# A change to a kernel

A Trainium2 kernel in raw Bass. Each change is traced through the code before it is run; then its result is given, and at the end why.

## The inputs

The reference program's inputs, by name, type and shape:

~~~text
x: float32 [32, 128, 128]
ctx_1024: float32 [32, 128, 128]
L0_attn_wq: float32 [16, 128, 8]
L0_attn_bq: float32 [16, 1, 8]
L0_attn_wk: float32 [16, 128, 8]
L0_attn_bk: float32 [16, 1, 8]
L0_attn_wv: float32 [16, 128, 8]
L0_attn_bv: float32 [16, 1, 8]
L0_attn_wo: float32 [128, 128]
L0_attn_bo: float32 [128]
L0_xattn_Wk: float32 [8, 8]
L0_xattn_Wq: float32 [8, 8]
L0_xattn_Wv: float32 [8, 8]
L0_xattn_Wo: float32 [128, 128]
L0_ffn_W1: float32 [512, 128]
L0_ffn_b1: float32 [512]
L0_ffn_W2: float32 [128, 512]
L0_ffn_b2: float32 [128]
~~~

## The kernel

This version passes the check below. Parts that the changes do not touch are left out, as marked.

~~~python
from contextlib import ExitStack
import concourse.bass as bass
from concourse import mybir
F32 = mybir.dt.float32
F16 = mybir.dt.float16
BF16 = mybir.dt.bfloat16
# ... lines 7 to 17 stand in the diff
SCALE = float(E) ** -0.5
EPS = 1e-5
# ... lines 20 to 25 stand in the diff
MROW = 256.0
# ... lines 27 to 33 stand in the diff
NCH = B * S // CH
NU = NCH * NHC
NG = B // 4
RNG, TOP, SC, INV, ZR, ZU, ZP, LO, HI, OUT, ROUT, EOUT = range(12)
# ... lines 38 to 40 left out
INT_ORDER = [u for c in range(NCH) for u in sorted(range(c * NHC, (c + 1) * NHC), key=lambda u: u not in DVE_ALONE)]
STACKS_READY = (2, 17)
MASKS_READY = 3
# ... lines 44 to 49 stand in the diff
        self.kind = "S" if k in KEYS_S else "C"
        self.J, self.rep, self.k = J, rep, k
        keys = KEYS_S if self.kind == "S" else KEYS_C
        self.i = keys.index(k)
        self.pair, self.half = divmod(self.i, 2)
        if rep == 0:
            self.n = self.i
        elif rep == BODIES:
            self.n = 8 * BODIES - 4 + self.i
        else:
            self.n = J * 8 + (k - 4)
        self.m = (J * 4 + self.i) if self.kind == "S" else (J * 4 + (self.i - 4))
        self.batch = self.m
        self.par = k % 2
        if rep == 0 or rep == BODIES:
            self.n2 = self.n // 2
        else:
            self.n2 = J * 4 + (k // 2 - 2)
# ... lines 68 to 73 stand in the diff
    while k >= SLOTS:
        J, rep, k = J + 1, rep + 1, k - SLOTS
    return J, rep, k
def task(J, rep, k):
    J, rep, k = place(J, rep, k)
    kinds = range(0, BODIES) if k in KEYS_S else range(1, BODIES + 1)
    return Task(J, rep, k) if rep in kinds else None
def task_before(J, rep, k):
    for back in range(0, 2 * SLOTS):
        t = task(J, rep, k - back)
        if t is not None:
            return t
    return None
def event(J, rep, k, offset):
    for p in range(2):
        at = 4 * p + offset
        if at % SLOTS == k:
            return p, J + (1 - at // SLOTS), rep + (1 - at // SLOTS)
    return None
def has_s(rep):
    return 0 <= rep < BODIES
def has_c(rep):
    return 1 <= rep <= BODIES
def over_slots(eng, slot):
    for J in range(-1, FIRST):
# ... lines 99 to 103 left out
    for J in range(LAST, BODIES + 1):
# ... lines 105 to 108 left out
def decoder_layer(nc, xT, xN, cT, cN, wq, wk, wv, bq, bk, bv, woT_u, bo, Wk, Wq, Wv, woT_x,
                  w1T, b1, w2T, b2, out):
    with ExitStack() as ctx:
        def sb(name, shape, dt=F32):
            return ctx.enter_context(nc.sbuf_tensor(name, shape, dt))
        def sem(name):
            return ctx.enter_context(nc.semaphore(name))
        ident, ident_b = sb("ident", [128, 128]), sb("ident_b", [128, 128], BF16)
# ... lines 117 to 121 left out
        wo_self, wo_cross, wo_raw = sb("wo_self", [128, D]), sb("wo_cross", [128, D]), sb("wo_raw", [128, D])
        bo_wide, bias_self = sb("bo_wide", [128, D]), sb("bias_self", [128, D])
# ... lines 124 to 126 left out
        zero_col, zero_all = sb("zero_col", [128, 1]), sb("zero_all", [128, D // 2])
        eps_col, magic_col, unmagic_col = sb("eps_col", [128, 1]), sb("magic_col", [128, 1]), sb("unmagic_col", [128, 1])
# ... lines 129 to 137 left out
        xN_in = [sb(f"xN_in{p}", [128, 2, D]) for p in range(2)]
        cN_in = [sb(f"cN_in{p}", [128, 2, D]) for p in range(2)]
        x_bias = [sb(f"x_bias{p}", [128, 2, D]) for p in range(2)]
        q_full, k_full, ck_full = sb("q_full", [128, PAIR]), sb("k_full", [128, PAIR]), sb("ck_full", [128, PAIR])
        cq_full = [sb(f"cq_full{p}", [128, PAIR]) for p in range(2)]
        parts = {n: sb(f"parts_{n}", [128, 2, PAIR], F16) for n in NAMES}
        words = HQ * PAIR // 2
        stack = {n: [arena_h[:, (2 * i + p) * words:(2 * i + p + 1) * words].bitcast(F16)
                     .rearrange("r (a t) -> r a t", a=HQ) for p in range(2)] for i, n in enumerate(NAMES)}
        x1_all = arena_q[:, 0:B * D].rearrange("p (b d) -> p b d", b=B)
        v_aug = [arena_q[:, B * D + k * 512:B * D + (k + 1) * 512].rearrange("p (h c) -> p h c", h=H)
# ... lines 149 to 164 stand in the diff
        x_magic = [sb(f"x_magic{i}", [128, CH]) for i in range(2)]
        x_int = [sb(f"x_int{i}", [128, CH], BF16) for i in range(2)]
        ext, ext_all = [sb(f"ext{i}", [128, 2]) for i in range(2)], [sb(f"ext_all{i}", [128, 2]) for i in range(2)]
# ... lines 168 to 171 left out
        o_ln, o_raw = [sb(f"o_ln{i}", [128, 8]) for i in range(2)], [sb(f"o_raw{i}", [128, 8]) for i in range(2)]
        o_newt = [sb(f"o_newt{i}", [128, 4, 8]) for i in range(2)]
        ident_out = sb("ident_out", [128, 128])
# ... lines 175 to 182 stand in the diff
        ps_o = bank(7)
        s_w = {n: sem(f"{n}_landed") for n in ("w_self", "w_cross", "w_ffn")}
        s_x = [sem(f"x_landed{p}") for p in range(2)]
        s_c = [sem(f"ctx_landed{p}") for p in range(2)]
        s_stack = {n: [sem(f"stack_{n}{p}_landed") for p in range(2)] for n in NAMES}
        s_maxrow = [sem(f"max_row_landed{i}") for i in range(2)]
        s_x1 = [sem(f"x1_stored{i}") for i in range(2)]
        s_out = [sem(f"out_stored{i}") for i in range(4)]
        pool_setup, dve_setup, pe_setup = sem("pool_setup"), sem("dve_setup"), sem("pe_setup")
        pool_step, dve_step = sem("pool_step"), sem("dve_step")
        p1, p2, pv = sem("scores_done"), sem("shifted_done"), sem("pv_done")
        mt, tu, ta, oo, tx = (sem("max_turned"), sem("u_turned"), sem("att_turned"), sem("o_done"),
                              sem("x1_turned"))
# ... lines 196 to 204 stand in the diff
        xb, vc, mm = sem("x_bias_done"), sem("v_ctx_done"), sem("min_max_done")
        f_ext, f_all = sem("extremes_done"), sem("extremes_shared")
        f_xm, f_xi, f_xt, f_xo = (sem("x_magic_done"), sem("x_int_done"), sem("x_int_turned"), sem("xqT_done"))
        f_h, f_g, f_mx = sem("ffn1_done"), sem("gelu_done"), sem("h_extreme_done")
        f_hm, f_hd, f_hi = sem("h_magic_act"), sem("h_magic_dve"), sem("h_int_done")
        f_b, f_id, f_y = sem("x2_bias_done"), sem("ident_out_done"), sem("ffn2_done")
        f_bs, f_ag, f_ln, f_rx, f_nw = (sem("o_stats_done"), sem("o_mean_var_done"), sem("o_ln_done"),
                                        sem("o_raw_done"), sem("o_newton_step"))
        f_za, f_zd = sem("o_normalised_act"), sem("o_normalised_dve")
        block = ctx.enter_context(nc.Block())
        def s_pairs(J, p):
            return J * 2 + p
        def c_pairs(J, p):
            return J * 2 + (p - 2)
        def s_last(J, rep, p):
            return Task(J, rep, KEYS_S[2 * p + 1])
        def c_last(J, rep, p):
# ... lines 222 to 229 stand in the diff
            return tile.rearrange("p (h e) -> p e h", h=H)
        def heads(tile):
            return tile.rearrange("p (b i j) c -> p b i j c", b=2, i=2)
        def by_group(tile):
            return tile.rearrange("p (e g a) -> p g e a", g=GROUPS, a=HQ)
        def in_groups(tile):
            return tile.rearrange("p (g e a) -> p g e a", g=GROUPS, a=HQ)
        def row(tile, t):
            return tile[:, bass.ds(t.batch, 1), :].rearrange("p b d -> p (b d)")
        @block.sync
        def _(sp):
            def ahead(count):
                return count if isinstance(count, int) else sp.to_reg(count)
# ... lines 243 to 274 left out
            def slot(J, rep, k):
# ... lines 276 to 287 left out
                if e and has_s(e[2]):
                    p, Jt, r = e
                    split = ahead(s_pairs(Jt, p) + 1)
# ... lines 291 to 297 stand in the diff
                for offset, name, which in ((5, "ck", K_PARTS), (6, "cq", Q_PARTS)):
                    e = event(J, rep, k, offset)
                    if e and has_c(e[2]):
                        p, Jt, r = e
                        split = ahead(c_pairs(Jt, p) + 1)
# ... lines 303 to 309 stand in the diff
                if t is not None and t.kind == "S":
                    kept = row(x1_all, t)
                    sp.wait_ge(xn, t.n + 1)
                    sp.dma_start(kept, x_new[t.par][:, :]).then_inc(s_x1[t.par], 16)
            over_slots(sp, slot)
            for g in range(NG):
                if g < NG - 1:
                    sp.wait_ge(f_za, g + 1)
# ... lines 318 to 323 left out
        def _(pool):
            step = [0]
            def own(ins):
                step[0] += 1
                ins.then_inc(pool_step, 1)
# ... lines 329 to 333 left out
            own(pool.affine_select(out=head_mask[:, :, :], in_=head_mask[:, :, :], compare_op=ALU.is_ge, fill=0.0,
                                   base=0, pattern=[[-E, H], [0, E]], channel_multiplier=1))
# ... lines 336 to 344 stand in the diff
            pool.memset(unmagic_col[:, :], -MAGIC)
            own(pool.memset(arena_q[:, B * D:], 0.0))
            for v in v_aug:
                for b in range(2):
                    for i in range(2):
                        last = pool.memset(heads(v)[:, b, i, :, 16 * i + E:16 * i + 16], 1.0)
# ... lines 351 to 357 left out
            def parts_free(name, p, Jt, r):
                self_ = name[0] == "s"
                if p == 1 or r > (0 if self_ else 1):
                    at = Jt if p == 1 else Jt - 1
                    pool.wait_ge(s_stack[name][1 - p], (at + 1 if self_ else at) * (16 * NTERM))
            def slot(J, rep, k):
                if rep == -1 and k == SLOTS - 1:
                    pool.wait_ge(dve_setup, W_READY)
                    pool.partition_all_reduce(w_abs_all[:, :], w_abs[:, :], 128, RMAX).then_inc(f_all, 1)
                    for name, value in (("ck", MROW), ("cq", 0.0)):
# ... lines 368 to 373 stand in the diff
                    c = s_pairs(Jt, p)
                    for i, (name, full) in enumerate((("sq", q_full), ("sk", k_full))):
# ... lines 376 to 389 stand in the diff
                    c = c_pairs(Jt, p)
                    pool.wait_ge(eck, c + 1)
                    parts_free("ck", p, Jt, r)
                    split("ck", ck_full[:, :], c)
# ... lines 394 to 414 stand in the diff
                pool.tensor_tensor(t, t, b2_wide[:, :].unsqueeze(1).broadcast_to([128, 8, D]),
                                   ALU.add).then_inc(f_b, 1)
            pool.wait_ge(f_ext, 2)
            pool.partition_all_reduce(ext_all[0][:, :], ext[0][:, :], 128, RMAX).then_inc(f_all, 1)
# ... lines 419 to 421 left out
            pool.wait_ge(f_ext, 4)
            pool.partition_all_reduce(ext_all[1][:, :], ext[1][:, :], 128, RMAX).then_inc(f_all, 1)
        @block.scalar
        def _(act):
            act.preload_act_table_set("natural_log_exp_and_others")
            for dst, src in ((bv_sb, bv), (wo_self, woT_u), (bo_wide, bo.partition_broadcast(128)), (wq_sb, wq),
                             (wk_sb, wk), (wv_sb, wv)):
                act.dma_start(dst[:, :], src).then_inc(s_w["w_self"], 16)
            for dst, src in ((bq_sb, bq), (bk_sb, bk)):
                for g in range(GROUPS):
                    act.dma_start(dst[GROUP_ROWS * g:GROUP_ROWS * g + GROUP_ROWS, :],
                                  src.rearrange("(e g a) o -> g e (a o)", g=GROUPS, a=HQ)[g]).then_inc(s_w["w_self"], 16)
            act.wait_ge(s_w["w_self"], 16 * W_SELF)
            act.wait_ge(pool_setup, 1)
            def slot(J, rep, k):
# ... lines 437 to 468 stand in the diff
                    c = s_pairs(Jt, p)
                    for i, (full, bias, name) in enumerate(((q_full, bq_sb, "sq"), (k_full, bk_sb, "sk"))):
                        act.wait_ge(pqk, c * 2 + (i + 1))
                        if r > 0 or p > 0:
                            act.wait_ge(split_done[name], c)
                        act.activation(full[:, :], ps_o[:, i * PAIR:(i + 1) * PAIR], ACT.Identity,
                                       bias=bias[:, :]).then_inc(eqk, 1)
                e = event(J, rep, k, 2)
                if e and has_s(e[2]):
# ... lines 478 to 484 stand in the diff
                        for i in range(2):
                            last = act.copy(v[:, :, i, :, 16 * i:16 * i + E], o[:, :, i, :, :])
                    last.then_inc(evv, 1)
                e = event(J, rep, k, 3)
                if e and has_c(e[2]):
                    p, Jt, r = e
                    c = c_pairs(Jt, p)
                    act.wait_ge(pck, c + 1)
# ... lines 493 to 513 stand in the diff
                if c >= 2:
                    act.wait_ge(f_xi, c - 1)
                act.activation(x_magic[c % 2][:, :], x2_all[:, c * 8:(c + 1) * 8, :].rearrange("p b d -> p (b d)"),
                               ACT.Identity, bias=magic_col[:, :], scale=qs[0][:, INV:INV + 1]).then_inc(f_xm, 1)
            def xqT_out(c):
                act.wait_ge(f_xt, c + 1)
                act.copy(xqT[:, c * CH:(c + 1) * CH], bank(c % 2).bitcast(BF16)).then_inc(f_xo, 1)
# ... lines 521 to 568 left out
        def _(dve):
# ... lines 570 to 605 left out
            def quantise_weights():
                dve.wait_ge(f_all, 1)
                own_setup(dve.tensor_scalar(w_scale[:, :], w_abs_all[:, :], 1.0 / 127.0, 1e-8, ALU.mult, ALU.max))
                own_setup(dve.reciprocal(w_inv[:, :], w_scale[:, :]))
                for j, (w, q) in enumerate(((w1_sb, w1_q), (w2_sb, w2_q))):
# ... lines 611 to 665 stand in the diff
                            dve.wait_ge(tx, x.m - 1)
# ... lines 667 to 695 stand in the diff
                step[0] += 1
                ins.then_inc(dve_step, 1)
                dve.wait_ge(dve_step, step[0])
            def scales(i):
# ... lines 700 to 707 left out
                own(dve.tensor_scalar(c(ZU), c(ZR), -MAGIC, -128.0, ALU.add, ALU.add))
                own(dve.tensor_scalar(c(ZP), c(ZU), -128.0, 127.0, ALU.max, ALU.min))
# ... lines 710 to 718 stand in the diff
            def x_ints(c):
                dve.wait_ge(f_xm, c + 1)
# ... lines 721 to 808 left out
        def _(pe):
# ... lines 810 to 815 left out
            pe.matmul(ps_o[:, 2 * D:3 * D], blk_v[:, :], wo_raw[:, :], start=True, stop=True,
                      skip_group_check=True).then_inc(pe_setup, 1)
            pe.wait_ge(dve_setup, CROSS_READY)
            def slot(J, rep, k):
                a = task(J, rep, k)
                b = task(J, rep, k + 2)
# ... lines 822 to 907 stand in the diff
                        if has_c(r if p == 1 else r - 1):
                            pe.wait_ge(eck, c_pairs(Jt if p == 1 else Jt - 1, 1 - p) + 1)
                        if r > 0 or p > 0:
                            pe.wait_ge(evv, c)
                        pe.matmul(ps_o[:, 0:PAIR], wq_g[:, :], xT_in[p][:, :], start=True, stop=True,
                                  skip_group_check=True)
                        pe.matmul(ps_o[:, PAIR:2 * PAIR], wk_g[:, :], xT_in[p][:, :], start=True, stop=True,
                                  skip_group_check=True).then_inc(pqk, 2)
                    elif offset == 2:
# ... lines 917 to 921 left out
                        last.then_inc(pvv, 1)
                    else:
                        pe.wait_ge(s_c[p], Jt * 32)
                        if has_s(r):
                            pe.wait_ge(evv, s_pairs(Jt, p) + 1)
                        elif p > 0:
# ... lines 928 to 966 stand in the diff
                if c >= 2:
                    pe.wait_ge(f_xo, c - 1)
                for b in range(8):
                    last = pe.transpose(bank(c % 2).bitcast(BF16)[:, b * S:(b + 1) * S],
                                        x_int[c % 2][:, b * S:(b + 1) * S], ident_b[:, :])
                last.then_inc(f_xt, 1)
# ... lines 973 to 1045 left out
~~~

## The check

Each version is built for the chip and then run in the instruction-level simulator with its race detector on. The run must end, and the outputs must be finite and agree with the reference within bounds. A version can fail by a data race, a semaphore race, a deadlock, NaN or inf, wrong values, a read of memory that it has not written, or a refusal by the build. The simulator fills memory that was never written with NaN and refuses most reads of bytes that still belong to an earlier tile.

## Change 1, to the kernel above

~~~diff
--- before.py
+++ after.py
@@ -7,11 +7,13 @@
 ALU = mybir.AluOpType
 ACT = mybir.ActivationFunctionType
 AXX = mybir.AxisListType.X
+AX2 = mybir.AxisListType.XY
 RMAX = bass.bass_isa.ReduceOp.max
 B, S, D, H, E = 32, 128, 128, 16, 8
 FF = 512
-NQ = 4
-HQ = H // NQ
+HALVES = 2
+HH = H // HALVES
+HQ = 4
 PAIR = 2 * S
 BODIES = B // 4
 SLOTS = 8
@@ -20,6 +22,7 @@
 NTERM = 3
 TERMS = NTERM * E
 GROUPS = 4
+GROUPS_HALF = GROUPS // HALVES
 GROUP_ROWS = 32
 MAX_AT = GROUP_ROWS - 1
 ROW_STEP = 4
@@ -27,7 +30,6 @@
 Q_PARTS = (0, 0, 1)
 K_PARTS = (0, 1, 0)
 MAGIC = 12582912.0
-BIG = 3.0e38
 NAMES = ("sq", "sk", "cq", "ck")
 NHC = FF // 128
 CH = 1024
@@ -44,6 +46,8 @@
 W_SELF = 14
 BV_READY, BIAS_READY, CROSS_READY, W_READY = 12, 13, 15, 19
 FIRST, LAST = 2, 7
+EXT_AT = [(4 * i, 4) for i in range(BODIES - 1)] + [(B - 4, 2), (B - 2, 2)]
+NEXT = len(EXT_AT)
 KEYS_S, KEYS_C = (0, 1, 4, 5), (2, 3, 6, 7)
 class Task:
     def __init__(self, J, rep, k):
@@ -68,6 +72,13 @@
     @property
     def first(self):
         return self.rep == 0 and self.i == 0
+    @property
+    def early(self):
+        return self.rep == 0 and self.i <= 1
+def last_c(batch):
+    J, i = divmod(batch, 4)
+    J += 1
+    return Task(J, J, KEYS_C[i])
 def place(J, rep, k):
     while k < 0:
         J, rep, k = J - 1, rep - 1, k + SLOTS
@@ -149,16 +160,17 @@
                  for k in range(SLOTS)]
         neg_max = [sb(f"neg_max{i}", [128, H]) for i in range(2)]
         max_rows = [sb(f"max_rows{i}", [H, S], F16) for i in range(2)]
-        probs = [sb(f"probs{r}", [128, HQ * S]) for r in range(NQ)]
+        probs = [sb(f"probs{i}", [128, HH * S]) for i in range(HALVES)]
         u_sb = sb("u_sb", [128, 2 * S])
         r_sum, att, attT = sb("r_sum", [128, H]), sb("att", [128, H, E]), sb("attT", [128, S])
         y_sb = [sb(f"y_sb{i}", [128, D]) for i in range(2)]
         stats = sb("stats", [128, 6])
         mean_var = [sb(f"mean_var{i}", [128, 2]) for i in range(2)]
-        ln_var, r_raw, newton = sb("ln_var", [128, 1]), sb("r_raw", [128, 1]), sb("newton", [128, 3])
+        var_eps, minus_half = [sb(f"var_eps{i}", [128, 1]) for i in range(2)], sb("minus_half", [128, 1])
+        rstd = [sb(f"rstd{i}", [128, 1]) for i in range(2)]
         x_new = [sb(f"x_new{i}", [128, D]) for i in range(2)]
         x2_all = sb("x2_all", [128, B, D])
-        run_max, run_min = sb("run_max", [128, D]), sb("run_min", [128, D])
+        x2_ext = sb("x2_ext", [128, 2, NEXT])
         hT = arena_h[:, :].rearrange("p (c t) -> p c t", c=NHC)
         hq = arena_q[:, :].bitcast(BF16).rearrange("p (c t) -> p c t", c=NHC)
         xqT = sb("xqT", [128, B * S], BF16)
@@ -175,8 +187,8 @@
         ps = ctx.enter_context(nc.psum_tensor("ps", [128, 8 * 512], F32))
         def bank(i, n=1):
             return ps[:, 512 * i:512 * (i + n)]
-        ps_s1 = [bank(0), bank(1)]
-        ps_s2 = [bank(2), bank(3)]
+        ps_s1 = bank(0, 2)
+        ps_s2 = bank(2, 2)
         ps_u = bank(4)
         ps_t = bank(5)
         ps_x = bank(6)
@@ -196,9 +208,9 @@
         pqk, pvv, pck = sem("qk_projected"), sem("v_projected"), sem("ck_projected")
         mx, rs, an, yy, bs, ag = (sem("max_done"), sem("recip_done"), sem("att_done"), sem("y_done"),
                                   sem("stats_done"), sem("mean_var_done"))
-        nw, xn = sem("newton_step"), sem("x_new_done")
-        ex, mte, ue, tae, lnv, rx, txe = (sem("exp_done"), sem("max_rows_out"), sem("u_out"), sem("attT_out"),
-                                          sem("ln_var_done"), sem("r_raw_done"), sem("cq_full_out"))
+        ve, rq, xn = sem("var_eps_done"), sem("rstd_done"), sem("x_new_done")
+        ex, mte, ue, tae, txe = (sem("exp_done"), sem("max_rows_out"), sem("u_out"), sem("attT_out"),
+                                 sem("cq_full_out"))
         eqk, evv, eck = sem("qk_full_out"), sem("v_out"), sem("ck_full_out")
         split_hi = {n: sem(f"split_hi_{n}") for n in NAMES}
         split_done = {n: sem(f"split_{n}") for n in NAMES}
@@ -222,8 +234,16 @@
             return Task(J, rep, KEYS_C[2 * p + 1])
         def magic_before(u):
             return u - sum(d < u for d in DVE_ALONE)
-        def scores_group(i):
-            return (i + 2) % GROUPS
+        def scores_group(half, g):
+            return GROUPS_HALF * half + g
+        def shifted_group(half, g):
+            return GROUPS_HALF * (1 - half) + g
+        def s_before(J, rep, k):
+            for back in range(2 * SLOTS):
+                t = task(J, rep, k - back)
+                if t is not None and t.kind == "S":
+                    return t
+            return None
         def low_words(tile):
             return tile.bitcast(mybir.dt.int16).rearrange("p (t w) -> p t w", w=2)[:, :, 0]
         def out_order(tile):
@@ -291,7 +311,7 @@
                     if r == 0:
                         sp.wait_ge(dve_setup, STACKS_READY[p])
                     if r > 0:
-                        sp.wait_ge(p2, ahead(s_last(Jt - 1, r - 1, p).n * NQ + NQ))
+                        sp.wait_ge(p2, ahead(s_last(Jt - 1, r - 1, p).n * HALVES + HALVES))
                     for name, which in (("sq", Q_PARTS), ("sk", K_PARTS)):
                         sp.wait_ge(split_done[name], split)
                         fill(name, which, p)
@@ -303,7 +323,7 @@
                         if r == 1 and name == "ck" and p == 0:
                             sp.wait_ge(pool_setup, 2)
                         if r > 1:
-                            sp.wait_ge(p2, ahead(c_last(Jt - 1, r - 1, p).n * NQ + NQ))
+                            sp.wait_ge(p2, ahead(c_last(Jt - 1, r - 1, p).n * HALVES + HALVES))
                         sp.wait_ge(split_done[name], split)
                         fill(name, which, p)
                 t = task(J, rep, k - 4)
@@ -336,9 +356,8 @@
             own(pool.affine_select(out=head_mask[:, :, :], in_=head_mask[:, :, :], compare_op=ALU.is_ge, fill=0.0,
                                    base=E - 1, pattern=[[E, H], [0, E]], channel_multiplier=-1))
             assert step[0] == MASKS_READY
-            pool.memset(run_max[:, :], -BIG)
-            pool.memset(run_min[:, :], BIG)
             pool.memset(eps_col[:, :], EPS)
+            pool.memset(minus_half[:, :], -0.5)
             pool.memset(zero_col[:, :], 0.0)
             pool.memset(zero_all[:, :], 0.0)
             pool.memset(magic_col[:, :], MAGIC)
@@ -368,6 +387,17 @@
                         for p in range(2):
                             last = pool.memset(stack[name][p][:, :, :], value)
                     last.then_inc(pool_setup, 1)
+                x = task(J, rep, k - 3)
+                def root():
+                    if x is None:
+                        return
+                    pool.wait_ge(ag, x.n + 1)
+                    pool.tensor_tensor(var_eps[x.par][:, :], mean_var[x.par][:, 1:2], eps_col[:, :], ALU.add).then_inc(ve, 1)
+                    pool.wait_ge(ve, x.n + 1)
+                    if not x.early:
+                        pool.wait_ge(xn, x.n - 1)
+                    pool.tensor_tensor(rstd[x.par][:, :], var_eps[x.par][:, :], minus_half[:, :], ALU.pow).then_inc(rq, 1)
+                rooted = False
                 e = event(J, rep, k, 2)
                 if e and has_s(e[2]):
                     p, Jt, r = e
@@ -376,14 +406,9 @@
                         pool.wait_ge(eqk, c * 2 + (i + 1))
                         parts_free(name, p, Jt, r)
                         split(name, full[:, :], c)
-                    pool.wait_ge(s_x[p], Jt * 32 + 32)
-                    if r > 0:
-                        pool.wait_ge(yy, s_last(Jt - 1, r - 1, p).n + 1)
-                    else:
-                        pool.wait_ge(dve_setup, BIAS_READY)
-                    pool.tensor_tensor(x_bias[p][:, :, :], xN_in[p][:, :, :],
-                                       bias_self[:, :].unsqueeze(1).broadcast_to([128, 2, D]),
-                                       ALU.add).then_inc(xb, 1)
+                        if i == 0:
+                            root()
+                            rooted = True
                 e = event(J, rep, k, 4)
                 if e and has_c(e[2]):
                     p, Jt, r = e
@@ -394,21 +419,37 @@
                 e = event(J, rep, k, 5)
                 if e and has_c(e[2]):
                     p, Jt, r = e
+                    pool.wait_ge(s_c[p], Jt * 32)
+                    if r > 1:
+                        pool.wait_ge(pv, c_last(Jt - 1, r - 1, p).n * HALVES + HALVES)
+                    for half in range(2):
+                        v = heads(v_aug[KEYS_C[2 * p + half]])
+                        x_in = cN_in[p][:, half, :].rearrange("p (b i j e) -> p b i j e", b=2, i=2, j=4)
+                        for i in range(2):
+                            last = pool.tensor_tensor(v[:, :, i, :, 16 * i:16 * i + E], x_in[:, :, i, :, :],
+                                                      zero_all[:, :].rearrange("p (b j e) -> p b j e", b=2, j=4),
+                                                      ALU.add)
+                    last.then_inc(vc, 1)
+                if not rooted:
+                    root()
+                e = event(J, rep, k, 4)
+                if e and has_s(e[2]):
+                    p, Jt, r = e
+                    pool.wait_ge(s_x[p], Jt * 32 + 32)
+                    if r > 0:
+                        pool.wait_ge(yy, s_last(Jt - 1, r - 1, p).n + 1)
+                    else:
+                        pool.wait_ge(dve_setup, BIAS_READY)
+                    pool.tensor_tensor(x_bias[p][:, :, :], xN_in[p][:, :, :],
+                                       bias_self[:, :].unsqueeze(1).broadcast_to([128, 2, D]),
+                                       ALU.add).then_inc(xb, 1)
+                e = event(J, rep, k, 5)
+                if e and has_c(e[2]):
+                    p, Jt, r = e
                     c = c_pairs(Jt, p)
                     pool.wait_ge(txe, c * 2 + 2)
                     parts_free("cq", p, Jt, r)
                     split("cq", cq_full[p][:, :], c)
-                    pool.wait_ge(s_c[p], Jt * 32)
-                    if r > 1:
-                        pool.wait_ge(pv, c_last(Jt - 1, r - 1, p).n * NQ + NQ)
-                    for half in range(2):
-                        v = heads(v_aug[KEYS_C[2 * p + half]])
-                        x = cN_in[p][:, half, :].rearrange("p (b i j e) -> p b i j e", b=2, i=2, j=4)
-                        for i in range(2):
-                            last = pool.tensor_tensor(v[:, :, i, :, 16 * i:16 * i + E], x[:, :, i, :, :],
-                                                      zero_all[:, :].rearrange("p (b j e) -> p b j e", b=2, j=4),
-                                                      ALU.add)
-                    last.then_inc(vc, 1)
             over_slots(pool, slot)
             def x2_bias(c):
                 t = x2_all[:, c * 8:(c + 1) * 8, :]
@@ -437,32 +478,37 @@
                 a = task(J, rep, k)
                 z = task(J, rep, k - 1)
                 w = task(J, rep, k - 2)
-                turned = task(J, rep, k - 4)
+                v = task(J, rep, k - 4)
                 nxt = task(J, rep, k + 1)
-                def exp(r):
+                def exp(half):
                     if a is None:
                         return
-                    act.wait_ge(p2, a.n * NQ + (r + 1))
+                    act.wait_ge(p2, a.n * HALVES + (half + 1))
                     if not a.first:
-                        act.wait_ge(pv, a.n * NQ + (r + 1 - NQ))
-                    act.activation(probs[r][:, :], ps_s2[r % 2], ACT.Exp, scale=SCALE).then_inc(ex, 1)
-                exp(0)
-                if z is not None:
-                    act.wait_ge(pv, z.n * NQ + NQ)
-                    if not z.first:
-                        act.wait_ge(tu, z.n)
-                    act.copy(u_sb[:, :], ps_u[:, 0:2 * S]).then_inc(ue, 1)
+                        act.wait_ge(pv, a.n * HALVES + (half + 1 - HALVES))
+                    act.activation(probs[half][:, :], ps_s2, ACT.Exp, scale=SCALE).then_inc(ex, 1)
                 if nxt is not None:
                     act.wait_ge(mt, nxt.n + 1)
                     if nxt.rep > 0 or nxt.i > 1:
                         act.wait_ge(s_maxrow[nxt.par], nxt.n2 * 16)
-                    act.mul(max_rows[nxt.par][:, :], ps_t[0:H, 0:S], 1.0 / MROW).then_inc(mte, 1)
-                if turned is not None and turned.kind == "S":
-                    act.wait_ge(tx, turned.m + 1)
-                    if turned.rep > 0:
-                        act.wait_ge(split_done["cq"], s_pairs(turned.J - 1, turned.pair) + 1)
-                    act.copy(cq_full[turned.pair][:, turned.half * S:turned.half * S + S], ps_x[:, 0:S]).then_inc(txe, 1)
+                    act.mul(max_rows[nxt.par][:, :], ps_x[0:H, S:2 * S], 1.0 / MROW).then_inc(mte, 1)
+                exp(0)
+                if v is not None and v.kind == "S":
+                    act.wait_ge(tx, v.m + 1)
+                    if v.rep > 0:
+                        act.wait_ge(split_done["cq"], s_pairs(v.J - 1, v.pair) + 1)
+                    act.copy(cq_full[v.pair][:, v.half * S:v.half * S + S], ps_x[:, 0:S]).then_inc(txe, 1)
+                if z is not None:
+                    act.wait_ge(pv, z.n * HALVES + HALVES)
+                    if not z.first:
+                        act.wait_ge(tu, z.n)
+                    act.copy(u_sb[:, :], ps_u[:, 0:2 * S]).then_inc(ue, 1)
                 exp(1)
+                if w is not None:
+                    act.wait_ge(ta, w.n + 1)
+                    if not w.first:
+                        act.wait_ge(oo, w.n)
+                    act.copy(attT[:, :], ps_x[:, 0:S]).then_inc(tae, 1)
                 e = event(J, rep, k, 1)
                 if e and has_s(e[2]):
                     p, Jt, r = e
@@ -478,7 +524,7 @@
                     p, Jt, r = e
                     act.wait_ge(pvv, s_pairs(Jt, p) + 1)
                     if r > 0:
-                        act.wait_ge(pv, s_last(Jt - 1, r - 1, p).n * NQ + NQ)
+                        act.wait_ge(pv, s_last(Jt - 1, r - 1, p).n * HALVES + HALVES)
                     for half in range(2):
                         v = heads(v_aug[KEYS_S[2 * p + half]])
                         o = ps_o[:, half * D:(half + 1) * D].rearrange("p (b i j e) -> p b i j e", b=2, i=2, j=4)
@@ -493,21 +539,6 @@
                     if r > 1 or p > 0:
                         act.wait_ge(split_done["ck"], c)
                     act.copy(ck_full[:, :], ps_o[:, 0:PAIR]).then_inc(eck, 1)
-                exp(2)
-                if w is not None:
-                    act.wait_ge(ag, w.n + 1)
-                    act.activation(ln_var[:, :], mean_var[w.par][:, 1:2], ACT.Ln, bias=eps_col[:, :]).then_inc(lnv, 1)
-                if z is not None:
-                    act.wait_ge(ta, z.n + 1)
-                    if not z.first:
-                        act.wait_ge(oo, z.n)
-                    act.copy(attT[:, :], ps_x[:, 0:S]).then_inc(tae, 1)
-                if w is not None:
-                    act.wait_ge(lnv, w.n + 1)
-                    if not w.first:
-                        act.wait_ge(nw, w.n * 3)
-                    act.activation(r_raw[:, :], ln_var[:, :], ACT.Exp, scale=-0.5).then_inc(rx, 1)
-                exp(3)
             over_slots(act, slot)
             act.preload_act_table(ACT.Gelu)
             def x_to_magic(c):
@@ -611,55 +642,55 @@
                     own_setup(dve.tensor_scalar(w[:, :], w[:, :], w_inv[:, j:j + 1], MAGIC, ALU.mult, ALU.add))
                     own_setup(dve.tensor_scalar(w[:, :], w[:, :], MAGIC - 127.0, MAGIC + 127.0, ALU.max, ALU.min))
                     own_setup(dve.tensor_scalar(q[:, :], w[:, :], -MAGIC, None, ALU.add))
+            def x2_extremes(i):
+                first, count = EXT_AT[i]
+                rows = x2_all[:, first:first + count, :]
+                dve.wait_ge(xn, last_c(first + count - 1).n + 1)
+                dve.tensor_reduce(x2_ext[:, 0, i:i + 1], rows, AX2, ALU.max).then_inc(mm, 1)
+                dve.tensor_reduce(x2_ext[:, 1, i:i + 1], rows, AX2, ALU.min, negate=True).then_inc(mm, 1)
             def slot(J, rep, k):
                 b = task(J, rep, k + 2)
                 z = task(J, rep, k - 1)
-                w = task(J, rep, k - 2)
                 x = task(J, rep, k - 3)
                 if rep == 0 and k == 2:
                     quantise_weights()
-                def maximum(r):
+                def maximum(half):
                     if b is None:
                         return
-                    dve.wait_ge(p1, b.n * NQ + (r + 1))
-                    if r == 0 and (b.rep > 0 or b.i > 1):
+                    dve.wait_ge(p1, b.n * HALVES + (half + 1))
+                    if half == 0 and (b.rep > 0 or b.i > 1):
                         dve.wait_ge(mt, b.n - 1)
-                    h = HQ * scores_group(r)
-                    dve.tensor_reduce(neg_max[b.par][:, h:h + HQ],
-                                      ps_s1[r % 2].rearrange("p (h k) -> p h k", h=HQ), AXX, ALU.max,
+                    dve.tensor_reduce(neg_max[b.par][:, HH * half:HH * half + HH],
+                                      ps_s1.rearrange("p (h k) -> p h k", h=HH), AXX, ALU.max,
                                       negate=True).then_inc(mx, 1)
                 maximum(0)
                 if x is not None:
-                    dve.wait_ge(rx, x.n + 1)
-                    dve.tensor_scalar(newton[:, 0:1], mean_var[x.par][:, 1:2], EPS, r_raw[:, :], ALU.add,
-                                      ALU.mult).then_inc(nw, 1)
-                if w is not None:
-                    dve.wait_ge(oo, w.n + 1)
-                    if w.kind == "S":
-                        dve.wait_ge(xb, s_pairs(w.J, w.pair) + 1)
-                        dst, own, residual = y_sb[w.par][:, :], ps_o[:, 0:D], x_bias[w.pair][:, w.half, :]
+                    dve.wait_ge(oo, x.n + 1)
+                    if x.kind == "S":
+                        dve.wait_ge(xb, s_pairs(x.J, x.pair) + 1)
+                        dst, own, residual = y_sb[x.par][:, :], ps_o[:, 0:D], x_bias[x.pair][:, x.half, :]
                     else:
-                        dve.wait_ge(s_x1[w.par], (w.J * 2 + (w.i // 2 - 1)) * 16)
-                        dst, own, residual = by_group(y_sb[w.par][:, :]), by_group(ps_o[:, 0:D]), in_groups(row(x1_all, w))
+                        dve.wait_ge(s_x1[x.par], (x.J * 2 + (x.i // 2 - 1)) * 16)
+                        dst, own, residual = by_group(y_sb[x.par][:, :]), by_group(ps_o[:, 0:D]), in_groups(row(x1_all, x))
                     dve.tensor_tensor(dst, own, residual, ALU.add).then_inc(yy, 1)
-                if x is not None:
-                    dve.wait_ge(nw, x.n * 3 + 1)
-                    dve.tensor_scalar(newton[:, 1:2], newton[:, 0:1], r_raw[:, :], -0.5, ALU.mult,
-                                      ALU.mult).then_inc(nw, 1)
+                    dve.wait_ge(yy, x.n + 1)
+                    dve.bn_stats(stats[:, :], y_sb[x.par][:, :]).then_inc(bs, 1)
+                    dve.wait_ge(bs, x.n + 1)
+                    dve.bn_aggr(mean_var[x.par][:, :], stats[:, :]).then_inc(ag, 1)
+                if rep == BODIES:
+                    x2_extremes(k)
                 maximum(1)
-                if x is not None:
-                    dve.wait_ge(nw, x.n * 3 + 2)
-                    dve.tensor_scalar(newton[:, 2:3], newton[:, 1:2], 1.5, r_raw[:, :], ALU.add,
-                                      ALU.mult).then_inc(nw, 1)
-                if w is not None:
-                    dve.wait_ge(yy, w.n + 1)
-                    dve.bn_stats(stats[:, :], y_sb[w.par][:, :]).then_inc(bs, 1)
                 if z is not None:
-                    u = ps_t[:, 128:384].rearrange("p (h c) -> p h c", c=16)
+                    u = ps_t[:, 0:2 * S].rearrange("p (h c) -> p h c", c=16)
                     dve.wait_ge(tu, z.n + 1)
                     dve.reciprocal(r_sum[:, :], u[:, :, E]).then_inc(rs, 1)
+                    dve.wait_ge(rs, z.n + 1)
+                    if not z.first:
+                        dve.wait_ge(ta, z.n)
+                    dve.tensor_tensor(att[:, :, :], u[:, :, 0:E], r_sum[:, :].unsqueeze(2).broadcast_to([128, H, E]),
+                                      ALU.mult).then_inc(an, 1)
                 if x is not None:
-                    dve.wait_ge(nw, x.n * 3 + 3)
+                    dve.wait_ge(rq, x.n + 1)
                     if x.kind == "S":
                         if x.rep > 0 or x.i > 1:
                             dve.wait_ge(s_x1[x.par], (x.J * 2 + x.i // 2) * 16)
@@ -667,29 +698,8 @@
                         dst, src = in_groups(x_new[x.par][:, :]), by_group(y_sb[x.par][:, :])
                     else:
                         dst, src = row(x2_all, x), y_sb[x.par][:, :]
-                    dve.tensor_scalar(dst, src, mean_var[x.par][:, 0:1], newton[:, 2:3],
+                    dve.tensor_scalar(dst, src, mean_var[x.par][:, 0:1], rstd[x.par][:, :],
                                       ALU.subtract, ALU.mult).then_inc(xn, 1)
-                if z is not None:
-                    dve.wait_ge(rs, z.n + 1)
-                    if w is not None:
-                        dve.wait_ge(bs, w.n + 1)
-                    if not z.first:
-                        dve.wait_ge(ta, z.n)
-                    dve.tensor_tensor(att[:, :, :], u[:, :, 0:E], r_sum[:, :].unsqueeze(2).broadcast_to([128, H, E]),
-                                      ALU.mult).then_inc(an, 1)
-                if w is not None:
-                    if z is None:
-                        dve.wait_ge(bs, w.n + 1)
-                    dve.bn_aggr(mean_var[w.par][:, :], stats[:, :]).then_inc(ag, 1)
-                t = task(J, rep, k - 4)
-                if t is not None and t.kind == "C":
-                    dve.wait_ge(xn, t.n + 1)
-                    if not (t.rep == 1 and t.i == 0):
-                        dve.wait_ge(mm, t.m * 2)
-                    dve.tensor_tensor(run_max[:, :], run_max[:, :], row(x2_all, t), ALU.max).then_inc(mm, 1)
-                    dve.tensor_tensor(run_min[:, :], run_min[:, :], row(x2_all, t), ALU.min).then_inc(mm, 1)
-                maximum(2)
-                maximum(3)
             over_slots(dve, slot)
             step = [0]
             def own(ins):
@@ -710,9 +720,9 @@
                 own(dve.tensor_scalar(c(LO), c(ZP), -1.0, -128.0, ALU.mult, ALU.add))
                 own(dve.tensor_scalar(c(HI), c(ZP), -1.0, 127.0, ALU.mult, ALU.add))
                 own(dve.tensor_tensor(c(OUT), c(SC), w_scale[:, i:i + 1], ALU.mult))
-            dve.wait_ge(mm, 2 * B)
-            dve.tensor_reduce(ext[0][:, 0:1], run_max[:, :], AXX, ALU.max).then_inc(f_ext, 1)
-            dve.tensor_reduce(ext[0][:, 1:2], run_min[:, :], AXX, ALU.min, negate=True).then_inc(f_ext, 1)
+            x2_extremes(NEXT - 1)
+            dve.wait_ge(mm, 2 * NEXT)
+            dve.tensor_reduce(ext[0][:, :], x2_ext[:, :, :], AXX, ALU.max).then_inc(f_ext, 2)
             dve.wait_ge(f_all, 2)
             scales(0)
             assert step[0] == X_SCALES
@@ -822,86 +832,111 @@
                 z = task(J, rep, k - 1)
                 w = task(J, rep, k - 2)
                 x = task(J, rep, k - 3)
-                nxt = task(J, rep, k + 1)
+                v = task(J, rep, k - 4)
                 def operands(t):
                     kind = "s" if t.kind == "S" else "c"
                     tok = slice(t.half * S, t.half * S + S)
                     return stack[kind + "q"][t.pair][:, :, tok], stack[kind + "k"][t.pair][:, :, tok]
-                def before_scores(i):
-                    if b is None:
-                        return
-                    if i == 0 and b.half == 0:
-                        fills = b.J + 1 if b.kind == "S" else b.J
-                        for s in ("q", "k"):
-                            pe.wait_ge(s_stack[("s" if b.kind == "S" else "c") + s][b.pair], fills * (16 * NTERM))
-                    if i > 1 or not b.first:
-                        pe.wait_ge(mx, b.n * NQ + (i - 1))
-                def before_shifted(i):
-                    if a is None:
-                        return
-                    if i == 0:
-                        pe.wait_ge(s_maxrow[a.par], a.n2 * 16 + 16)
-                    if i > 1 or not a.first:
-                        pe.wait_ge(ex, a.n * NQ + (i - 1))
-                def both(i):
-                    before_scores(i)
-                    before_shifted(i)
+                def scores(half):
+                    if b is not None:
+                        if half == 0 and b.half == 0:
+                            fills = b.J + 1 if b.kind == "S" else b.J
+                            for n in ("q", "k"):
+                                pe.wait_ge(s_stack[("s" if b.kind == "S" else "c") + n][b.pair], fills * (16 * NTERM))
+                        if half > 0 or not b.first:
+                            pe.wait_ge(mx, b.n * HALVES + half)
+                    if a is not None:
+                        if half == 0:
+                            pe.wait_ge(s_maxrow[a.par], a.n2 * 16 + 16)
+                        if half > 0 or not a.first:
+                            pe.wait_ge(ex, a.n * HALVES + half)
                     for j in range(HQ):
-                        if b is not None:
-                            q, kk = operands(b)
-                            g = GROUP_ROWS * scores_group(i)
-                            last = pe.matmul(ps_s1[i % 2][:, j * S:(j + 1) * S], q[g:g + MAX_AT, j, :], kk[g:g + MAX_AT, j, :],
-                                             start=True, stop=True, skip_group_check=True)
-                            if j == HQ - 1:
-                                last.then_inc(p1, 1)
-                        if a is not None:
-                            q, kk = operands(a)
-                            g = GROUP_ROWS * i
-                            last = pe.matmul(ps_s2[i % 2][:, j * S:(j + 1) * S], kk[g:g + GROUP_ROWS, j, :],
-                                             q[g:g + GROUP_ROWS, j, :], start=True, stop=True, skip_group_check=True)
-                            if j == HQ - 1:
-                                last.then_inc(p2, 1)
-                def product(t, r):
+                        for g in range(GROUPS_HALF):
+                            at = (HQ * g + j) * S
+                            last = j == HQ - 1 and g == GROUPS_HALF - 1
+                            if b is not None:
+                                q, kk = operands(b)
+                                r = GROUP_ROWS * scores_group(half, g)
+                                ins = pe.matmul(ps_s1[:, at:at + S], q[r:r + MAX_AT, j, :], kk[r:r + MAX_AT, j, :],
+                                                start=True, stop=True, skip_group_check=True)
+                                if last:
+                                    ins.then_inc(p1, 1)
+                            if a is not None:
+                                q, kk = operands(a)
+                                r = GROUP_ROWS * shifted_group(half, g)
+                                ins = pe.matmul(ps_s2[:, at:at + S], kk[r:r + GROUP_ROWS, j, :], q[r:r + GROUP_ROWS, j, :],
+                                                start=True, stop=True, skip_group_check=True)
+                                if last:
+                                    ins.then_inc(p2, 1)
+                def product(t, half):
                     if t is None:
                         return
-                    pe.wait_ge(ex, t.n * NQ + (r + 1))
-                    if r == 0:
+                    pe.wait_ge(ex, t.n * HALVES + (half + 1))
+                    if half == 0:
                         if not t.first:
                             pe.wait_ge(ue, t.n)
                         if t.kind == "S":
                             pe.wait_ge(evv, s_pairs(t.J, t.pair) + 1)
                         else:
                             pe.wait_ge(vc, c_pairs(t.J, t.pair) + 1)
-                    blk, i = divmod(r, 2)
-                    for j in range(HQ):
-                        last = pe.matmul(ps_u[32 * j:32 * j + 32, blk * S:(blk + 1) * S], v_aug[t.k][:, HQ * r + j, :],
-                                         probs[r][:, j * S:(j + 1) * S], start=(i == 0), stop=(i == 1),
-                                         skip_group_check=True)
+                    blk = 1 - half
+                    for g in range(GROUPS_HALF):
+                        for j in range(HQ):
+                            last = pe.matmul(ps_u[32 * j:32 * j + 32, blk * S:(blk + 1) * S],
+                                             v_aug[t.k][:, HQ * shifted_group(half, g) + j, :],
+                                             probs[half][:, (HQ * g + j) * S:(HQ * g + j + 1) * S],
+                                             start=(g == 0), stop=(g == GROUPS_HALF - 1), skip_group_check=True)
                     last.then_inc(pv, 1)
-                both(0)
-                product(z, 3)
-                if nxt is not None:
-                    pe.wait_ge(mx, nxt.n * NQ + NQ)
+                scores(0)
+                product(z, 1)
+                if x is not None:
+                    pe.wait_ge(tae, x.n + 1)
+                    before = task_before(J, rep, k - 4)
+                    if before is not None:
+                        pe.wait_ge(yy, before.n + 1)
+                    Jp, rp, kp = place(J, rep, k - 1)
+                    for offset, n in ((1, eqk), (2, evv), (3, eck)):
+                        e = event(Jp, rp, kp, offset)
+                        if e and (has_c(e[2]) if offset == 3 else has_s(e[2])):
+                            p, Jt, r = e
+                            pe.wait_ge(n, {1: s_pairs(Jt, p) * 2 + 2, 2: s_pairs(Jt, p) + 1,
+                                           3: c_pairs(Jt, p) + 1}[offset])
+                    pe.matmul(ps_o[:, 0:D], attT[:, :], (wo_self if x.kind == "S" else wo_cross)[:, :],
+                              start=True, stop=True, skip_group_check=True).then_inc(oo, 1)
+                if v is not None and v.kind == "S":
+                    pe.wait_ge(xn, v.n + 1)
+                    pe.wait_ge(mte, task_before(J, rep, k + 1).n + 1)
+                    pe.wait_ge(tae, task_before(J, rep, k - 3).n + 1)
+                    turned = s_before(J, rep, k - 5)
+                    if turned is not None:
+                        pe.wait_ge(txe, turned.m + 1)
+                    pe.transpose(ps_x[:, 0:S], x_new[v.par][:, :], ident[:, :]).then_inc(tx, 1)
+                scores(1)
+                product(a, 0)
+                if z is not None:
+                    pe.wait_ge(ue, z.n + 1)
                     before = task_before(J, rep, k - 2)
                     if before is not None:
                         pe.wait_ge(an, before.n + 1)
-                    pe.transpose(ps_t[0:H, 0:S], neg_max[nxt.par][:, :], ident[:, :]).then_inc(mt, 1)
-                both(1)
-                product(a, 0)
-                if z is not None:
-                    pe.wait_ge(ue, z.n + 1)
-                    pe.wait_ge(mte, task_before(J, rep, k + 1).n + 1)
                     for blk in range(2):
-                        last = pe.transpose(ps_t[:, 128 + blk * S:128 + (blk + 1) * S], u_sb[:, blk * S:(blk + 1) * S],
+                        last = pe.transpose(ps_t[:, blk * S:(blk + 1) * S], u_sb[:, blk * S:(blk + 1) * S],
                                             ident[:, :])
                     last.then_inc(tu, 1)
+                if w is not None:
+                    pe.wait_ge(an, w.n + 1)
+                    pe.wait_ge(mte, task_before(J, rep, k + 1).n + 1)
+                    turned = s_before(J, rep, k - 4)
+                    if turned is not None:
+                        pe.wait_ge(txe, turned.m + 1)
+                    pe.transpose(ps_x[:, 0:S], att[:, :, :].rearrange("p h e -> p (h e)"), ident[:, :]).then_inc(ta, 1)
                 for offset in (1, 2, 3):
                     e = event(J, rep, k, offset)
                     if not e or not (has_c(e[2]) if offset == 3 else has_s(e[2])):
                         continue
                     p, Jt, r = e
-                    if w is not None:
-                        pe.wait_ge(yy, w.n + 1)
+                    before = task_before(J, rep, k - 3)
+                    if before is not None:
+                        pe.wait_ge(yy, before.n + 1)
                     if offset == 1:
                         c = s_pairs(Jt, p)
                         pe.wait_ge(s_x[p], Jt * 32 + 32)
@@ -928,39 +963,15 @@
                             pe.wait_ge(eck, c_pairs(Jt, p))
                         pe.matmul(ps_o[:, 0:PAIR], g_cross[:, :], cT_in[p][:, :], start=True, stop=True,
                                   skip_group_check=True).then_inc(pck, 1)
-                both(2)
-                product(a, 1)
-                if z is not None:
-                    pe.wait_ge(an, z.n + 1)
-                    turned = [t for t in (task(J, rep, k - 4 - i) for i in range(2 * SLOTS))
-                              if t is not None and t.kind == "S"]
-                    if turned:
-                        pe.wait_ge(txe, turned[0].m + 1)
-                    pe.transpose(ps_x[:, 0:S], att[:, :, :].rearrange("p h e -> p (h e)"), ident[:, :]).then_inc(ta, 1)
-                both(3)
-                product(a, 2)
-                if z is not None:
-                    pe.wait_ge(tae, z.n + 1)
-                    if w is not None:
-                        pe.wait_ge(yy, w.n + 1)
-                    for offset, s in ((1, eqk), (2, evv), (3, eck)):
-                        e = event(J, rep, k, offset)
-                        if e and (has_c(e[2]) if offset == 3 else has_s(e[2])):
-                            p, Jt, r = e
-                            pe.wait_ge(s, {1: s_pairs(Jt, p) * 2 + 2, 2: s_pairs(Jt, p) + 1,
-                                           3: c_pairs(Jt, p) + 1}[offset])
-                    pe.matmul(ps_o[:, 0:D], attT[:, :], (wo_self if z.kind == "S" else wo_cross)[:, :],
-                              start=True, stop=True, skip_group_check=True).then_inc(oo, 1)
-                if x is not None and x.kind == "S":
-                    pe.wait_ge(xn, x.n + 1)
-                    if z is None:
-                        before = task_before(J, rep, k - 1)
+                if b is not None:
+                    pe.wait_ge(mx, b.n * HALVES + HALVES)
+                    before = task_before(J, rep, k - 2)
+                    if before is not None:
                         pe.wait_ge(tae, before.n + 1)
-                        turned = [t for t in (task(J, rep, k - 4 - i) for i in range(2 * SLOTS))
-                                  if t is not None and t.kind == "S"]
-                        if turned:
-                            pe.wait_ge(txe, turned[0].m + 1)
-                    pe.transpose(ps_x[:, 0:S], x_new[x.par][:, :], ident[:, :]).then_inc(tx, 1)
+                    turned = s_before(J, rep, k - 4)
+                    if turned is not None:
+                        pe.wait_ge(txe, turned.m + 1)
+                    pe.transpose(ps_x[0:H, S:2 * S], neg_max[b.par][:, :], ident[:, :]).then_inc(mt, 1)
             over_slots(pe, slot)
             def turn_x(c):
                 pe.wait_ge(f_xi, c + 1)
~~~

### Trace

1. The hunks, in order.
   - Constants: `HALVES`, `HH`, `EXT_AT`; `BIG` removed; properties `early`, `last_c`.
   - Buffers: `probs` becomes two [128, 1024] tiles; `var_eps`, `minus_half`, `rstd` replace `ln_var`, `r_raw`, `newton`; `x2_ext` replaces `run_max` and `run_min`.
   - PSUM: `ps_s1` is banks 0-1, `ps_s2` banks 2-3; the max transpose moves from `ps_t` to `ps_x[0:H, S:2 * S]` (bank 6).
   - Semaphores: `ve`, `rq` in; `nw`, `lnv`, `rx` out.
   - SP: p2 counts scaled by `HALVES`.
   - Pool: `root()` with pow; `x_bias` moves from offset 2 to 4; the cross v copy moves ahead of the cq split.
   - ACT: two exps per task; `max_rows` first in the slot; `attT` for task k-2.
   - DVE: two maxima per task; LayerNorm for k-3; `x2_extremes`.
   - PE: two score halves; output projection for k-3; x_new transpose for k-4; max transpose for `b` = task k+2.

2. Score banks. `at = (HQ * g + j) * S`: g=0 covers columns 0-511, g=1 covers 512-1023. In half 0, `ps_s1` uses row groups 0 and 1 in banks 0 and 1, and `ps_s2` uses groups 2 and 3 in banks 2 and 3. Could two row tiles write one bank together? Within a half each bank has one group. Between halves, `pe.wait_ge(mx, b.n * HALVES + half)` and `pe.wait_ge(ex, a.n * HALVES + half)` wait for the readers, which follow the earlier matmuls. This closes.

3. Product. Half 0 takes groups 2, 3 into blk 1; half 1 takes groups 0, 1 into blk 0. `start=(g == 0)` opens each quadrant 32j once and g=1 adds to it. Could opening blk 0 damage blk 1, in the same bank? The PSUM page of the Trainium skill says first_mm clears bits, not data, over bank × quadrant; blk 1 is already complete by then. Head indices match: `HQ * shifted_group(half, g) + j` reads v for the heads held by that half's probs. Closed.

4. Exp counts. For task n, exp(0) waits pv ≥ 2n-1, which is half 0 of task n-1, so probs[0] is free; exp(1) waits 2n, which is half 1 of that task. PE's product(z,1) precedes product(a,0) in the slot, so the order of increments agrees. PE's scores(1) needs exp(0), which ACT runs after the `max_rows` copy alone. No cycle here.

5. LayerNorm. DVE in slot k does yy, bs, ag for x; Pool `root()` waits `ag`, writes `var_eps`, waits `ve`, and writes `rstd`; DVE waits `rq, x.n + 1`. Rewriting `rstd[par]` waits xn ≥ n-1, which is task n-2's reader. `minus_half` and `eps_col` are memset by Pool during setup, before any `root()`, and Pool's wait in the `own(...)` memset that follows covers them. The legality of pow on Pool is something the Trainium skill does not say.

6. `x_bias`. Event offset 4 with p=0 is slot 4 for rep+1: it waits yy for key 1 of the present rep, and DVE does that at slot 4 (x = 1). The previous Pool slot's `root()` precedes it, so DVE can get there. The first use of the new value is slot 11. Closed.

7. Extremes. `EXT_AT` has 9 entries: seven of 4 batches, then (28,2) and (30,2). At rep 8, slots k=0..7 take entries 0..7; entry 8 follows the loop. Slot 7 takes batches 28 and 29: keys 2, 3 of rep 8, whose xn comes at slots 5 and 6. The last reduction waits mm ≥ 18 = 2·9, and `f_ext` gets 2. Every column is written. Closed.

8. Bank 6, steady slots. PE writes tx, ta and mt there; ACT reads for mte, txe and tae. tx waits mte of the latest task through k+1, tae through k-3 and the earlier txe. ta waits mte and the latest txe, while the projection of x has already waited tae for x. mt waits tae for w and the latest txe. It has no mte wait of its own: it relies on the ta branch, `if w is not None:` ... `pe.wait_ge(mte, task_before(J, rep, k + 1).n + 1)`. Question: is there a slot that has `b` but no `w`, with an earlier max transpose still being read?

9. First trips. S keys of rep 0 are 0, 1, 4, 5; rep -1 has no tasks. Slot (J=-1, rep=-1, k=6): `b` = task 0; PE runs scores for it, waits mx ≥ 2, and writes `ps_x[0:H, S:2 * S]`, making mt 1. Slot (-1, -1, 7): `b` = task 1, while a, z, w, x, v are all None. ACT in that slot has nxt = task 0: `act.wait_ge(mt, nxt.n + 1)`, then `act.mul(max_rows[nxt.par][:, :], ps_x[0:H, S:2 * S], 1.0 / MROW).then_inc(mte, 1)`.

10. PE's waits in slot 7, in full. scores(0): b.half is 1, so no stack wait; mx ≥ 2. scores(1): mx ≥ 3. Every product and transpose branch is skipped. Projections: for k=7 only offset 3 with p=1 matches, giving rep 0, and `has_c(0)` is false. Then `pe.wait_ge(mx, b.n * HALVES + HALVES)` is mx ≥ 4. `task_before(J, rep, k - 2)` and `s_before` look back over reps -1 to -3 and return None. PE then writes `ps_x[0:H, S:2 * S]` for task 1: the exact bytes ACT reads for task 0.

11. Does mx ≥ 4 imply ACT's read indirectly? DVE's maximum for task 1 waits p1 only; its mt wait needs `b.rep > 0 or b.i > 1`, and b.i is 1. That wait would not prove mte anyway. The other DVE branches in the slot need x, z, rep 8, or rep 0 with k == 2. SP's max-row DMA follows mte, but PE first waits `s_maxrow` when `a` is task 0, in slot 0, after this transpose. No path from ACT's first mul to PE's second mt write exists. Both touch bank 6, quadrant 0, so a bank collision is open too.

12. Other starts. At slots 0 and 1 of rep 0, `b` is a C key of rep 0, so it is None. At slot 2, `b` = task 4 and w = task 0, so the ta branch supplies mte. From there on w covers the write; in the tail b is None before w runs out. The hole is that one slot. The removed code put this transpose in `ps_t` behind `s_maxrow`, since `before_shifted(0)` for task 0 preceded the transpose for task 1.

13. Ranking. The unordered ACT read and PE write in bank 6 at slot (-1, 7) are met on every build, early in the run. In time ACT may well finish first, but no semaphore orders the pair, so the race detector should report it before any output is compared. The legality of pow on Pool is the remaining uncertainty. The forecast is a data race.

Verdict before the run: it fails with a data race (chance of passing: 10 in 100).

### Result

The version failed with a data race.

~~~text
PsumBankConflict: PSUM bank conflict (core 0): PE WRITE(ps) and the earlier Activation READ(ps) both use PSUM bank 6, partitions 0-31, and nothing orders them: the earlier instruction is Activation instruction #27 and engine PE is only synchronized with Activation instructions through #22.
Prior Instruction I-1115 : ACT Activation wait:S[max_turned]>=1 out=[dt.float16@max_rows0_set:[[128, 16], [1, 128]]] in=[dt.float32@ps_set+3200:[[4096, 16], [1, 128]], 0, 0.00390625, 0] func=ActivationFunctionType.Identity  update:S[max_rows_out]++1
Current Instruction I-3242 :  PE Matmult wait:S[max_done]>=4 out=[dt.float32@ps_set+3200:[[4096, 16], [1, 128]]] in=[dt.float32@ident_set:[[128, 128], [1, 128]], dt.float32@neg_max1_set:[[16, 128], [1, 16]]] start_tensor_calc=True stop_tensor_calc=True is_transpose=True tile_size=(128, 32) tile_position=(0, 0)  update:S[max_turned]++1
~~~

## Trying a fix

Steps 9 to 11 found this fault: PE waits `max_done` for 4, then writes bank 6 at `ps_set+3200` while Activation #27 may read it; PE knows Activation only through #22. The transpose itself must wait for `mte` of the previous task, `b.n`.

~~~diff
--- before.py
+++ after.py
@@ -966,4 +966,6 @@
                 if b is not None:
                     pe.wait_ge(mx, b.n * HALVES + HALVES)
+                    if not b.first:
+                        pe.wait_ge(mte, b.n)
                     before = task_before(J, rep, k - 2)
                     if before is not None:
~~~

The copy for task `b.n - 1` raises `mte` to `b.n`, so the new wait orders that read before the next max transpose. ACT makes this copy first in the same slot, from a transpose of an earlier slot, so no cycle appears; later slots with `w` already wait for this count. The fault stopped the run early, so the new Pool pow, the moved bias work or numerical bounds may still hide a second one. Chance of passing: 73 in 100.

The patched version passed the check.

The pass confirms that the one missing wait was the fault and that nothing hid behind it for this check, the Pool `ALU.pow` and the numerical bounds included. It says nothing of a chip, where the patched version was not run. The patch cures the fault: in later slots with `b` the same count is already waited for, so it gives up only PE's overlap with the first copy. No other place needs mending.

## Why change 1 failed

A bank and quadrant of PSUM that ScalarE still reads may be written by TensorE only after waits that, directly or through other engines, order the write after that read; here the wait on VectorE's progress carries no such order. The rule comes from the message and from the PSUM page of the Trainium skill: the two engines in one bank and quadrant at once raise PSUM_COLLISION and can spoil the read. Before the change, the `s_maxrow` wait of step 12 protected this transpose; that the max-row DMA follows `mte` rests on SP lines that are left out. The chip is exposed if the two overlap; not run.

The trace in hindsight. The forecast was right. Steps 9 to 11 decided it.

Step 12's "From there on w covers the write" is false. At rep 1, slots 0 and 1, b is C key 2 or 3 while w would be rep 0's key 6 or 7, so it is None. The v branch covers both: v is key 4 or 5 of rep 0 and it waits `mte` for `task_before(J, rep, k + 1)`. Step 12's single hole still stands. Step 1 lists `last_c` as a property; it is a plain function.

The patched version keeps `ALU.pow` on Pool, so its pass settles step 5's doubt for build and simulator.

To carry over. When a PSUM transpose moves to another bank or slot, check in the pipeline's first slots, where most tasks are None, that a wait which runs in that slot or before it orders the write after the previous reader. A wait inside an optional branch counts only where that branch runs.
